# A change to a kernel

A Trainium2 kernel in raw Bass. Each change is traced through the code before it is run; then its result is given, and at the end why.

## The inputs

From the reference program:

~~~python
kernel_name = 'mk_seq_postln_d1_jaxref_r8_343fdb'
_drawn_inputs = setup_inputs
def setup_inputs(seed: int=0):
    np.random.seed(seed)
    _w = jnp.asarray
    def _L0_attn_setup():
        import jax, jax.numpy as jnp
        import numpy as np
        NUM_HEADS = 16
        HIDDEN = 128
        HEAD_DIM = HIDDEN // NUM_HEADS
        B, L = (2, 256)
        key = jax.random.key(seed)
        ks = jax.random.split(key, 5)
        scale = 1.0 / np.sqrt(HIDDEN)
        return {'x': jax.random.normal(ks[0], (B, L, HIDDEN), dtype=jnp.float32), 'Wq': jax.random.normal(ks[1], (HIDDEN, HIDDEN), dtype=jnp.float32) * scale, 'Wk': jax.random.normal(ks[2], (HIDDEN, HIDDEN), dtype=jnp.float32) * scale, 'Wv': jax.random.normal(ks[3], (HIDDEN, HIDDEN), dtype=jnp.float32) * scale, 'Wo': jax.random.normal(ks[4], (HIDDEN, HIDDEN), dtype=jnp.float32) * scale}
    _L0_attn_in = _L0_attn_setup()
    def _L0_ffn_setup():
        import jax, jax.numpy as jnp
        import numpy as np
        B, L, D = (2, 128, 128)
        HID, E, K = (256, 8, 2)
        key = jax.random.key(seed)
        ks = jax.random.split(key, 4)
        std = 0.02
        return {'x': jax.random.normal(ks[0], (B, L, D), dtype=jnp.float32), 'router_scale': jnp.ones((D,), dtype=jnp.float32), 'router_w': jax.random.normal(ks[1], (D, E), dtype=jnp.float32) * std, 'gating_w': jax.random.normal(ks[2], (E, 2, HID, D), dtype=jnp.float32) * std, 'linear_w': jax.random.normal(ks[3], (E, HID, D), dtype=jnp.float32) * std, 'per_expert_scale': jnp.ones((E,), dtype=jnp.float32)}
    _L0_ffn_in = _L0_ffn_setup()
    _d = {'L0_attn_x': _L0_attn_in['x'], 'L0_attn_Wq': _L0_attn_in['Wq'], 'L0_attn_Wk': _L0_attn_in['Wk'], 'L0_attn_Wv': _L0_attn_in['Wv'], 'L0_attn_Wo': _L0_attn_in['Wo'], 'L0_ffn_router_scale': _L0_ffn_in['router_scale'], 'L0_ffn_router_w': _L0_ffn_in['router_w'], 'L0_ffn_gating_w': _L0_ffn_in['gating_w'], 'L0_ffn_linear_w': _L0_ffn_in['linear_w'], 'L0_ffn_per_expert_scale': _L0_ffn_in['per_expert_scale']}
    _x0 = _d['L0_attn_x']
    _d['L0_attn_x'] = jax.random.normal(jax.random.fold_in(jax.random.key(seed), 1), (1, 2048, 128), dtype=_x0.dtype)
    del _x0
    return _d
def setup_inputs(seed=0):
    import zlib
    import numpy as np
    out = dict(_drawn_inputs(seed))
    spreads = {'L0_ffn_router_scale': (1.0, 0.6), 'L0_ffn_per_expert_scale': (1.0, 0.6)}
    factors = {'L0_attn_Wq': 3.459,
     'L0_ffn_router_w': 8.0,
     'L0_ffn_gating_w': 8.0,
     'L0_ffn_linear_w': 8.0}
    for name, (base, spread) in spreads.items():
        noise = np.random.default_rng([zlib.crc32(name.encode()), seed]).standard_normal(out[name].shape)
        drawn = base * np.exp(spread * noise) if base else spread * noise
        out[name] = jnp.asarray(drawn.astype(out[name].dtype))
    for name, factor in factors.items():
        out[name] = (out[name] * factor).astype(out[name].dtype)
    return out
~~~

## The kernel

This version passes the check below. Parts that the changes do not touch are left out, as marked.

~~~python
from contextlib import ExitStack
import concourse.bass as bass
from concourse import mybir
from concourse.alu_op_type import AluOpType as ALU
F32 = mybir.dt.float32
F32R = mybir.dt.float32r
I32 = mybir.dt.int32
U32 = mybir.dt.uint32
ACT = mybir.ActivationFunctionType
AX = mybir.AxisListType
P = 128
D = 128
T = 2048
CHUNKS = T // P
GROUP = 4
GROUPS = CHUNKS // GROUP
PAIR = 2
PAIRS = CHUNKS // PAIR
PE_PAIRS = (3, 5, 6, 7)
POOL_PAIRS = (1, 2, 4)
V_PAIR = PAIRS - 1
H, HD = 16, 8
HE = HD + 1
KV = H * HE * HD
HEADS = [(0, 6), (6, 12), (12, 16)]
E, K, HID = 8, 2, 256
HB = HID // P
REGION = T + P
SPARE = E * REGION
BUFS = 8
FULL = T * K // P
TILES = FULL + E - 1
ROUNDS, REST = divmod(TILES, BUFS)
NSPARE = TILES - FULL
PADS = E + NSPARE
ROW = D + 2
LN_EPS, RMS_EPS, DEN_MIN = 1e-5, 1e-6, 1e-6
BELOW = -3.0e38
CONST = {}
_at = 0
for _name, _n in (("tri", P), ("stri", P), ("ident", P), ("ones", P), ("block", H * HE), ("desc", GROUP * E),
                  ("tok", K * GROUP), ("ebase", E), ("tile", TILES), ("half", GROUP), ("pad", PADS)):
    CONST[_name] = (_at, _at + _n)
    _at += _n
NCONST = _at
class Steps:
    def __init__(self, eng, sem):
        self.eng, self.sem, self.base, self.n = eng, sem, 0, 0
    def start(self, base):
        self.base, self.n = base, 0
    def ready(self, last=0):
        self.eng.wait_ge(self.sem, self.base + self.n - last)
    def did(self, ins):
        ins.then_inc(self.sem, 1)
        self.n += 1
    def chain(self, ins):
        self.did(ins)
        self.ready()
def build(nc, xT, x, wqkv, wo, rw, rscale, pes, gate_w, lin_w, consts, out):
    zbuf = nc.dram_tensor("zbuf", (SPARE + NSPARE * P, ROW), F32, kind="Internal").ap()
    both = nc.dram_tensor("both", (K * T + PADS * P, D), F32, kind="Internal").ap()
    with ExitStack() as ctx:
        def sb(name, shape, dt=F32):
            return ctx.enter_context(nc.sbuf_tensor(name, shape, dt))
        def bank(name, shape):
            return ctx.enter_context(nc.psum_tensor(name, shape, F32))
        def sem(name):
            return ctx.enter_context(nc.semaphore(name))
        C = sb("C", [P, NCONST])
        def const(name):
            a, b = CONST[name]
            return C[:, a:b]
        w_qkv = sb("w_qkv", [P, 3 * D])
        w_o = sb("w_o", [P, D])
# ... lines 75 to 118 left out
        R = {n: sb("r_" + n, [P, GROUP, E]) for n in names}
# ... lines 120 to 139 left out
        skip = sb("skip", [P, E])
        past = sb("past", [1, TILES, E])
        pskip = sb("pskip", [1, TILES, E])
        te_f = sb("te_f", [1, TILES])
        tr_f = sb("tr_f", [1, TILES])
        tr_g = sb("tr_g", [1, TILES])
        te_g = sb("te_g", [1, TILES])
        tile_e = sb("tile_e", [1, TILES], I32)
        tile_r = sb("tile_r", [1, TILES], I32)
        zin = sb("zin", [P, BUFS, ROW])
        zin_hi = sb("zin_hi", [P, 2, P], F32R)
        zin_lo = sb("zin_lo", [P, 2, P], F32R)
        gelu = sb("gelu", [P, 2, HID])
        act = sb("act", [P, 2, HID])
        actT = sb("actT", [P, 2, HB, P])
        yout = sb("yout", [P, BUFS, D])
        zall = sb("zall", [P, CHUNKS, D])
        pl = sb("pl", [P, CHUNKS, K, D])
# ... lines 158 to 163 left out
        B = [bank(f"bank{i}", [P, 512]) for i in range(8)]
# ... lines 165 to 231 left out
        padded = sem("padded")
        zin_loaded = [sem(f"zin_loaded{j}") for j in range(BUFS)]
        zinTp_done = sem("zinTp_done")
        w_hi_done = sem("w_hi_done")
# ... lines 236 to 243 left out
        yp_done = sem("yp_done")
        yout_done = sem("yout_done")
        placed = [sem(f"placed{j}") for j in range(BUFS)]
        pl_loaded = [sem(f"pl_loaded{g}") for g in range(PAIRS)]
        s1_done = sem("s1_done")
# ... lines 249 to 257 left out
        res_v_done = sem("res_v_done")
        stored = sem("stored")
        pads_done = sem("pads_done")
        scatter_go = sem("scatter_go")
        dve_steps = sem("dve_steps")
        def is_last(g):
            return isinstance(g, int) and g == GROUPS - 1
        def has_own(g):
            return isinstance(g, int) and g == GROUPS - 2
        def rows_of(g):
            return rows2 if has_own(g) else rows
        def slot_of(g):
            return slot2 if has_own(g) else slot
        def wait_for_rows(eng, g):
            if not has_own(g):
                eng.wait_ge(scattered, 16 * (K * GROUP * (g - 1 if is_last(g) else g) + 1))
        def total_of(g):
            c = slice(PAIR * g, PAIR * g + PAIR)
            return sum_ps[g].rearrange("p (c d) -> p c d", d=D) if g in PE_PAIRS else s2[:, c, :]
        def exists(g, m):
            return not isinstance(g, int) or 0 <= GROUP * g + m < CHUNKS
        def groups(eng, step, start=lambda g: None):
            for m in range(-2, 2):
                step(0, m, None)
            for m in range(2, 6):
                step(0, m, None)
            with eng.Fori(1, GROUPS - 1) as g:
                start(g)
                for m in range(2, 6):
                    step(g, m, m - 2)
            start(GROUPS - 1)
            for m in range(2, 6):
                step(GROUPS - 1, m, m - 2)
        def at(k):
            return slice(k, k + 1) if isinstance(k, int) else bass.ds(k, 1)
        def after(eng, signal, count):
            if not (isinstance(count, int) and count <= 0):
                eng.wait_ge(signal, count)
        def tiles(eng, *stages):
            def step(k, n, rounds=0):
                for lag, stage in stages:
                    if not isinstance(k, int) or 0 <= k - lag < TILES:
                        stage(k - lag, (n - lag) % BUFS, rounds + (n - lag) // BUFS)
            for k in range(REST):
                step(k, k)
            with eng.Fori(0, ROUNDS) as i:
                for b in range(BUFS):
                    step(BUFS * i + (REST + b), REST + b, i)
            for k in range(TILES, TILES + max(lag for lag, _ in stages)):
                step(k, k)
        block = ctx.enter_context(nc.Block())
        @block.sync
        def _(sp):
            sp.dma_start(w_qkv[:, :], wqkv).then_inc(w_loaded, 16)
            for j in range(GROUP):
                sp.dma_start(xTs[:, j, :], xT[:, j * P:(j + 1) * P]).then_inc(xT_loaded[j], 16)
                if j == 0:
                    sp.dma_start(C[:, :], consts).then_inc(c_loaded, 16)
            sp.dma_start(w_o[:, :], wo).then_inc(wr_loaded, 16)
            sp.dma_start(w_rs[:, :], rscale).then_inc(z_saved, 16)
            sp.dma_start(pes_b[:, :], pes).then_inc(wr_loaded, 16)
            sp.dma_start(xs[:, :, :], x.rearrange("(c p) d -> p c d", p=P)).then_inc(x_loaded, 16)
            def save_z(g):
                if is_last(g):
                    sp.wait_ge(z_done, GROUP * g + GROUP // 2)
                    sp.wait_ge(v_z_done, GROUP // 2)
                else:
                    sp.wait_ge(z_done, GROUP * g + GROUP)
                sp.dma_start(zall[:, bass.ds(GROUP * g, GROUP), :], zs[:, :, :]).then_inc(z_saved, 16)
            def load(g):
                for j in range(GROUP):
                    n = GROUP * g + j
                    sp.wait_ge(qkv_done, n - GROUP + 1)
                    sp.dma_start(xTs[:, j, :], xT[:, bass.ds(n * P, P)]).then_inc(xT_loaded[j], 16)
                if not isinstance(g, int):
                    save_z(g - 2)
            load(1)
            for i in range(GROUP):
                e = slice(i * E // GROUP, (i + 1) * E // GROUP)
                sp.dma_start(w_g[:, e, :], gate_w.rearrange("p (e h) -> p e h", e=E)[:, e, :])\
                  .then_inc(wg_loaded[i], 16)
            sp.dma_start(w_l[:, :], lin_w).then_inc(wl_loaded, 16)
            with sp.Fori(2, GROUPS) as g:
                load(g)
            save_z(GROUPS - 2)
            save_z(GROUPS - 1)
            sp.wait_ge(cnt_done, 1)
            sp.wait_ge(pads_done, 1)
            end = sp.alloc_register("rows_end")
            for e in range(E):
                sp.reg_load(end, cnt_i[0:1, e:e + 1])
                at = sp.snap(end, min_val=0, max_val=SPARE - P)
                sp.dma_start(zbuf[bass.ds(at, P), :], pads[:, e, :]).then_inc(padded, 16)
            sp.dma_start(zbuf[SPARE:, :].rearrange("(b p) r -> p b r", p=P), pads[:, E:, :]).then_inc(padded, 16)
            sp.wait_ge(table_done, 1)
            first_rows = []
            for b in range(BUFS):
                row = sp.alloc_register(f"tile_row{b}")
                sp.reg_load(row, tile_r[0:1, b:b + 1])
                first_rows.append(sp.snap(row, min_val=0, max_val=SPARE + (NSPARE - 1) * P))
            sp.wait_ge(padded, 16 * (E + 1))
            sp.wait_ge(scattered, 16 * (K * (CHUNKS - GROUP) + 1))
            sp.wait_ge(scattered2, 16 * K * GROUP)
            for b in range(BUFS):
                sp.dma_start(zin[:, b, :], zbuf[bass.ds(first_rows[b], P), :]).then_inc(zin_loaded[b], 16)
            with sp.Fori(1, ROUNDS) as i:
                for b in range(BUFS):
                    k = BUFS * i + b
                    sp.reg_load(row, tile_r[0:1, bass.ds(k, 1)])
                    at = sp.snap(row, min_val=0, max_val=SPARE + (NSPARE - 1) * P)
                    sp.wait_ge(placed[b], 16 * i)
                    sp.dma_start(zin[:, b, :], zbuf[bass.ds(at, P), :]).then_inc(zin_loaded[b], 16)
            for k in range(BUFS * ROUNDS, TILES):
                b = k % BUFS
                sp.reg_load(row, tile_r[0:1, k:k + 1])
                at_row = sp.snap(row, min_val=0, max_val=SPARE + (NSPARE - 1) * P)
                sp.wait_ge(placed[b], 16 * ROUNDS)
                sp.dma_start(zin[:, b, :], zbuf[bass.ds(at_row, P), :]).then_inc(zin_loaded[b], 16)
            for b in range(BUFS):
                sp.wait_ge(placed[b], 16 * (ROUNDS + (b < REST)))
            for g in range(PAIRS):
                a = K * g * PAIR * P
                sp.dma_start(pl[:, g * PAIR:(g + 1) * PAIR, :, :].rearrange("p c k d -> p c (k d)"),
                             both[a:a + K * PAIR * P, :].rearrange("(c p k) d -> p c (k d)", p=P, k=K))\
                  .then_inc(pl_loaded[g], 16)
            for g in range(PAIRS):
                if g == V_PAIR:
                    sp.wait_ge(res_v_done, PAIR)
                else:
                    sp.wait_ge(res_done, PAIR * (g + 1))
                sp.dma_start(out[g * PAIR * P:(g + 1) * PAIR * P, :].rearrange("(c p) d -> p c d", p=P),
                             res[:, g * PAIR:(g + 1) * PAIR, :]).then_inc(stored, 16)
            sp.wait_ge(stored, 16 * PAIRS)
        @block.gpsimd
        def _(pool):
            pool.dma_start(w_r0[:, :], rw).then_inc(scattered, 16)
            pool.memset(v1[:, :, :], 1.0).then_inc(pool_set_up, 1)
            pool.memset(pads[:, :, :], 0.0).then_inc(pool_set_up, 1)
            pool.wait_ge(c_loaded, 16)
            pool.wait_ge(pool_set_up, 2)
            pool.tensor_copy(pads[:, :, D + 1].bitcast(I32), const("pad"))\
                .then_inc(pads_done, 1)
            def outer(g, m):
                n, s = GROUP * g + m, m % GROUP
                pool.wait_ge(phi_done, n + 1)
                after(pool, pre_done, 3 * (n - GROUP + 1))
                a = v1[:, s, :].rearrange("p (h e) -> p h e", e=HE).unsqueeze(3).to_broadcast([P, H, HE, HD])
                b = qk[:, s, D:2 * D].rearrange("p (h d) -> p h d", d=HD).unsqueeze(2).to_broadcast([P, H, HE, HD])
                pool.tensor_tensor(kv[:, s, :].rearrange("p (h e d) -> p h e d", e=HE, d=HD), a, b,
                                   ALU.mult).then_inc(kv_done, 1)
            def norm_pow(g):
                pool.wait_ge(vare_done, g + 1)
                pool.tensor_tensor(rstd[:, :], vare[:, :], const("half"), ALU.pow).then_inc(rstd_done, 1)
            def rms_pow(g):
                pool.wait_ge(zsqe_done, g + 1)
                pool.tensor_tensor(rrms[:, :], zsqe[:, :], const("half"), ALU.pow).then_inc(rrms_done, 1)
            def scatter(g, part=range(GROUP), of_rank=range(K)):
                pool.wait_ge(route_done, g + 1)
                for j in part:
                    pool.wait_ge(rows_done, GROUP * g + j + 1)
                    for r in of_rank:
                        c = r * GROUP + j
                        pool.indirect_dma_start(
                            zbuf, bass.IndirectOffsetOnAxis(ap=slot_of(g)[:, c:c + 1].bitcast(U32), axis=0),
                            rows_of(g)[:, j, r, :], None)\
                            .then_inc(scattered2 if has_own(g) else scattered, 16)
            def step(g, m, route):
                if route == 0:
                    if g >= 2:
                        scatter(g - 2, (0,))
                    norm_pow(g - 1)
                if route == 2:
                    rms_pow(g - 1)
                if exists(g, m + 2):
                    outer(g, m + 2)
                if route == 0 and g >= 2:
                    scatter(g - 2, (1,))
                if route == 2 and g >= 2:
                    scatter(g - 2, (2, 3))
            for m in range(-2, 2):
                step(0, m, None)
            for g in range(GROUPS):
                for m in range(2, 6):
                    step(g, m, m - 2 if g else None)
            last = GROUPS - 1
            norm_pow(last)
            scatter(last - 1, (0,), (0,))
            rms_pow(last)
            scatter(last - 1, (0,), (1,))
            scatter(last - 1, (1, 2, 3))
            scatter(last)
            def place(k, b):
                pool.wait_ge(yout_done, k + 1)
                pool.sem_inc(scatter_go, 1)
                pool.indirect_dma_start(
                    both, bass.IndirectOffsetOnAxis(ap=zin[:, b, D + 1:D + 2].bitcast(U32), axis=0),
                    yout[:, b, :], None).then_inc(placed[b], 16)
            with pool.Fori(0, ROUNDS) as i:
                for b in range(BUFS):
                    place(BUFS * i + b, b)
            for k in range(BUFS * ROUNDS, TILES):
                place(k, k % BUFS)
            def power(g):
                c = slice(PAIR * g, PAIR * g + PAIR)
                pool.wait_ge(fvar_done, g + 1)
                pool.tensor_tensor(frs[:, c], fvar[:, c], const("half")[:, 0:PAIR], ALU.pow).then_inc(frs_done, 1)
            def add(g):
                c = slice(PAIR * g, PAIR * g + PAIR)
                pool.wait_ge(pl_loaded[g], 16)
                pool.tensor_tensor(s1[:, c, :], pl[:, c, 0, :], pl[:, c, 1, :], ALU.add).then_inc(s1_done, 1)
            for g in range(PAIRS + 2):
                if g in POOL_PAIRS:
                    add(g)
                if g >= 2:
                    power(g - 2)
        @block.tensor
        def _(pe):
            def project(g, m):
                n = GROUP * g + m
                pe.wait_ge(xT_loaded[m % GROUP], 16 * (g + m // GROUP + 1))
                after(pe, act_in, 3 * n)
                pe.matmul(qkv_ps[:, 0:3 * D], xTs[:, m % GROUP, :], w_qkv[:, :], start=True, stop=True)\
                  .then_inc(qkv_done, 1)
            def prefix(g, m):
                n, s = GROUP * g + m, m % GROUP
                pe.wait_ge(phi_done, n + 1)
                after(pe, oT_done, n - 1)
                pe.transpose(qT_ps, qk[:, s, 0:D], const("ident")).then_inc(qTp_done, 1)
                pe.wait_ge(kv_done, n + 1)
                for b, (h0, h1) in enumerate(HEADS):
                    after(pe, pre_used, 3 * (n - 1) + b + 1 if not isinstance(g, int) or n else 0)
                    c0, c1 = h0 * HE * HD, h1 * HE * HD
                    pe.matmul(pre_ps[b][:, 0:c1 - c0], const("tri"), kv[:, s, c0:c1], start=True, stop=True)\
                      .then_inc(pre_done, 1)
            def state(g, m):
                n, s = GROUP * g + m, m % GROUP
                pe.wait_ge(state_used, n + 1)
                pe.matmul(state_ps, qk[:, s, D:2 * D], v1[:, s, :], start=False, stop=False,
                          skip_group_check=True).then_inc(state_done, 1)
                pe.wait_ge(qT_done, n + 1)
# ... lines 498 to 500 left out
            def turn_o(g, m):
                n = GROUP * g + m
                pe.wait_ge(o_done, n + 1)
                pe.wait_ge(qT_done, n + 2 if exists(g, m + 1) else CHUNKS)
                pe.transpose(oT_ps, o[:, m % 2, :], const("ident")).then_inc(oTp_done, 1)
            def put_out(g, m):
                n = GROUP * g + m
                after(pe, y_used, n)
                pe.matmul(y_ps, const("ident"), xs[:, at(n), :].rearrange("p c d -> p (c d)"),
                          start=True, stop=False)
                pe.wait_ge(oT_done, n + 1)
                pe.matmul(y_ps, oT[:, m % 2, :], w_o[:, :], start=False, stop=True).then_inc(y_done, 1)
            def turn_z(g):
                pe.wait_ge(z_done, GROUP * g + GROUP)
                for i in range(GROUP):
                    t = pe.transpose(turn_ps[:, i * P:(i + 1) * P], zs[:, i, :], const("ident"))
                t.then_inc(zTp_done, 1)
            def logits(g):
                pe.wait_ge(zT_done, g + 1)
                for i in range(GROUP):
                    t = pe.matmul(lg_ps[:, E * i:E * i + E], zT[:, i, :], w_r[:, :], start=True, stop=True)
                t.then_inc(lg_done, 1)
            def turn_last_z():
                pe.wait_ge(z_done, CHUNKS - GROUP // 2)
                for i in range(GROUP // 2):
                    t = pe.transpose(turn_ps[:, i * P:(i + 1) * P], zs[:, i, :], const("ident"))
                t.then_inc(zTp_done, 1)
                pe.wait_ge(v_z_done, GROUP // 2)
                pe.wait_ge(act_in, 3 * CHUNKS)
                for i in range(GROUP // 2, GROUP):
                    t = pe.transpose(qkv_ps[:, i * P:(i + 1) * P], zs[:, i, :], const("ident"))
                t.then_inc(zTp_done, 1)
            def last_logits():
                for i in range(GROUP):
                    if i % (GROUP // 2) == 0:
                        pe.wait_ge(zT_done, GROUPS + i // (GROUP // 2))
                    t = pe.matmul(lg_ps[:, E * i:E * i + E], zT[:, i, :], w_r[:, :], start=True, stop=True)
                t.then_inc(lg_done, 1)
            def ranks(g):
                pe.wait_ge(ind_done, g + 1)
                flat = R["ind"][:, :, :].rearrange("p c e -> p (c e)")
                n = GROUP * E
                pe.matmul(rank_ps[:, 0:n], const("stri"), flat, start=True, stop=True).then_inc(rank_done, 1)
                pe.matmul(rank_ps[:, n:2 * n], const("ones"), flat, start=True, stop=True).then_inc(rank_done, 1)
            def clear_state():
                pe.wait_ge(c_loaded, 16)
                pe.wait_ge(set_up, 1)
                pe.matmul(state_ps, zero[:, 0:P], zero[:, :], start=True, stop=False, skip_group_check=True)\
                  .then_inc(state_zero, 1)
            pe.wait_ge(w_loaded, 16)
            def step(g, m, route):
                if route == 2:
                    if exists(g, m - 1):
                        prefix(g, m - 1)
                    if exists(g, m + 2):
                        project(g, m + 2)
                    pe.wait_ge(qT_done, GROUP * g + m if exists(g, m - 1) else CHUNKS)
                    turn_z(g - 1)
                    if exists(g, m - 1):
                        state(g, m - 1)
                    pe.wait_ge(y_used, GROUP * g + m - 2 if exists(g, m - 3) else CHUNKS)
                    logits(g - 1)
                    if exists(g, m - 2):
                        turn_o(g, m - 2)
                        pe.wait_ge(lgs_done, g)
                        put_out(g, m - 2)
                    return
                first = isinstance(g, int) and g == 0 and m == 1
                if exists(g, m + 2) and not first:
                    project(g, m + 2)
                if isinstance(g, int) and g == 0 and m == -1:
                    clear_state()
                if exists(g, m - 1):
                    prefix(g, m - 1)
                if first:
                    project(g, m + 2)
                if exists(g, m - 2):
                    turn_o(g, m - 2)
                if route == 3 and exists(g, m - 1):
                    pe.wait_ge(inter_used, GROUP * g + m - 1)
                    ranks(g - 1)
                    pe.wait_ge(rank_used, g)
                if exists(g, m - 1):
                    state(g, m - 1)
                if exists(g, m - 2):
                    if isinstance(g, int) and g == 0 and m == 2:
                        pe.wait_ge(set_up, 3)
                        pe.wait_ge(wr_loaded, 32)
                        pe.wait_ge(x_loaded, 16)
                    put_out(g, m - 2)
                if route == 3 and not exists(g, m - 1):
                    ranks(g - 1)
            groups(pe, step)
            last = GROUPS - 1
            turn_last_z()
            last_logits()
            ranks(last)
            expert = [pe.alloc_register(f"expert{b}") for b in range(4)]
            def look_up(k, b):
                pe.reg_load(expert[b % 4], tile_e[0:1, at(k)])
            def expert_of(b):
                return pe.snap(expert[b % 4], min_val=0, max_val=E - 1)
            def turn_in(k, b, rnd):
                pe.wait_ge(zin_loaded[b], 16 * (rnd + 1))
                pe.transpose(zinT_ps[b % 2][:, 0:P], zin[:, b, 0:D], const("ident")).then_inc(zinTp_done, 1)
            def gates(k, b, rnd):
                e = expert_of(b)
                hi, lo = w_hi[:, bass.ds(e, 1), :], w_lo[:, bass.ds(e, 1), :]
                hi, lo = (w.rearrange("p e h -> p (e h)") for w in (hi, lo))
                pe.wait_ge(zin_lo_done, k + 1)
                g = gate_ps[b % 2][:, :]
                pe.matmul(g, zin_hi[:, b % 2, :], hi, start=True, stop=False)
                pe.matmul(g, zin_hi[:, b % 2, :], lo, start=False, stop=False)
                pe.matmul(g, zin_lo[:, b % 2, :], hi, start=False, stop=True).then_inc(gate_done, 1)
                if not isinstance(k, int) or k + 1 < TILES:
                    look_up(k + 1, b + 1)
            def output(k, b, rnd):
                e = expert_of(b)
                pe.wait_ge(actT_done, k + 1)
                for h in range(HB):
                    mm = pe.matmul(yout_ps[b % 2][:, 0:D], actT[:, b % 2, h, :],
                                   w_l[:, bass.ds(e * (HB * D) + h * D, D)], start=(h == 0), stop=(h == HB - 1))
                mm.then_inc(yp_done, 1)
            def turn_act(k, b, rnd):
                pe.wait_ge(act_done, k + 1)
                for h in range(HB):
                    mm = pe.transpose(actT_ps[b % 2][:, h * P:(h + 1) * P], act[:, b % 2, h * P:(h + 1) * P],
                                      const("ident"))
                mm.then_inc(actTp_done, 1)
            pe.wait_ge(w_lo_done, E)
            pe.wait_ge(wl_loaded, 16)
            pe.wait_ge(table_done, 1)
            pe.wait_ge(route_done, GROUPS)
            look_up(0, 0)
            tiles(pe, (0, turn_in), (1, gates), (3, output), (2, turn_act))
            pe.wait_ge(z_saved, 16 * (GROUPS + 1))
            pe.wait_ge(yout_done, TILES)
            for g in PE_PAIRS:
                c = slice(PAIR * g, PAIR * g + PAIR)
                pe.matmul(sum_ps[g], const("ident"), zall[:, c, :].rearrange("p c d -> p (c d)"),
                          start=True, stop=False)
            for g in PE_PAIRS:
                c = slice(PAIR * g, PAIR * g + PAIR)
                pe.wait_ge(pl_loaded[g], 16)
                pe.matmul(sum_ps[g], const("ident"), pl[:, c, 0, :], start=False, stop=False)
                pe.matmul(sum_ps[g], const("ident"), pl[:, c, 1, :], start=False, stop=True).then_inc(sum_done, 1)
        @block.scalar
        def _(ac):
            def inputs(g, m):
                n = GROUP * g + m
                ac.wait_ge(qkv_done, n + 1)
                after(ac, phi_done, n - 1)
                ac.activation(eqk[:, m % 2, :], qkv_ps[:, 0:2 * D], ACT.Exp).then_inc(act_in, 1)
                ac.activation(rqk[:, m % 2, :], qkv_ps[:, 0:2 * D], ACT.Relu).then_inc(act_in, 1)
                after(ac, state_done, n - GROUP + 1)
                after(ac, kv_done, n - GROUP + 1)
                ac.activation(v1[:, m % GROUP, :].rearrange("p (h e) -> p h e", e=HE)[:, :, 0:HD],
                              qkv_ps[:, 2 * D:3 * D].rearrange("p (h d) -> p h d", d=HD),
                              ACT.Copy).then_inc(act_in, 1)
            def copy_qT(g, m):
                n = GROUP * g + m
                ac.wait_ge(qTp_done, n + 1)
                after(ac, inter_done, n - 1)
                ac.copy(qT[:, m % 2, :], qT_ps).then_inc(qT_done, 1)
            def copy_oT(g, m):
                n = GROUP * g + m
                ac.wait_ge(oTp_done, n + 1)
                after(ac, y_done, n - 1)
                ac.copy(oT[:, m % 2, :], oT_ps).then_inc(oT_done, 1)
            def copy_y(g, m, aside):
                n, s = GROUP * g + m, m % GROUP
                ac.wait_ge(y_done, n + 1)
                after(ac, negm_done, g + m // GROUP)
                ac.activation(y[:, GROUP if aside else s, :], y_ps, ACT.Identity,
                              accum_out=ysum[:, s:s + 1]).then_inc(y_used, 1)
            def spread(g, chunks=range(GROUP)):
                ac.wait_ge(negm_done, g + 2 if is_last(g) and GROUP - 1 in chunks else g + 1)
                after(ac, y_moved, g)
                for i in chunks:
                    after(ac, ssq_done, GROUP * g + i)
                    ac.activation(junk[:, 0, :], y[:, i, :], ACT.Square, bias=negm[:, i:i + 1],
                                  accum_out=ssq[:, i:i + 1]).then_inc(ssq_done, 1)
            def normalise(g, chunks=range(GROUP)):
                ac.wait_ge(shift_done, g + 1)
                ac.wait_ge(rstd_done, g + 1)
                after(ac, rows_done, GROUP * g)
                ac.wait_ge(z_saved, 16 * (g + 1))
                for i in chunks:
                    ac.activation(zs[:, i, :], y[:, i, :], ACT.Identity, bias=shift[:, i:i + 1],
                                  scale=rstd[:, i:i + 1]).then_inc(z_done, 1)
            def move_y(g):
                ac.wait_ge(z_done, GROUP * g + GROUP)
                ac.wait_ge(y_used, GROUP * g + GROUP + 1)
                ac.copy(y[:, 0, :], y[:, GROUP, :]).then_inc(y_moved, 1)
            def squares(g, chunks=range(GROUP)):
                for i in chunks:
                    ac.wait_ge(z_done, GROUP * g + i + 1)
                    after(ac, zsq_done, GROUP * g + i)
                    ac.activation(junk[:, 1, :], zs[:, i, :], ACT.Square,
                                  accum_out=zsq[:, i:i + 1]).then_inc(zsq_done, 1)
            def copy_zT(g):
                ac.wait_ge(zTp_done, g + 1)
                ac.copy(zT[:, :, :].rearrange("p c t -> p (c t)"), turn_ps[:, :]).then_inc(zT_done, 1)
            def copy_last_zT():
                for half, turned in enumerate((turn_ps, qkv_ps)):
                    chunks = slice(half * GROUP // 2, (half + 1) * GROUP // 2)
                    ac.wait_ge(zTp_done, GROUPS + half)
                    ac.copy(zT[:, chunks, :].rearrange("p c t -> p (c t)"),
                            turned[:, chunks.start * P:chunks.stop * P]).then_inc(zT_done, 1)
            def copy_logits(g):
                ac.wait_ge(lg_done, g + 1)
                ac.copy(lgs[:, :, :].rearrange("p c e -> p (c e)"), lg_ps).then_inc(lgs_done, 1)
            def fill_rows(g):
                if is_last(g):
                    ac.wait_ge(v_z_done, GROUP // 2)
                wait_for_rows(ac, g)
                for i in range(GROUP):
                    ac.activation(rows_of(g)[:, i, :, 0:D], zs[:, i, :].unsqueeze(1).to_broadcast([P, K, D]),
                                  ACT.Copy).then_inc(rows_done, 1)
            def exp_logits(g):
                ac.wait_ge(dlog_done, g + 1)
                ac.activation(R["elog"][:, :, :], R["dlog"][:, :, :], ACT.Exp).then_inc(elog_done, 1)
            def split_weights(i):
                ac.wait_ge(wg_loaded[i], 16)
                for e in range(i * E // GROUP, (i + 1) * E // GROUP):
                    ac.copy(w_hi[:, e, :], w_g[:, e, :]).then_inc(w_hi_done, 1)
            ac.preload_act_table_set("exp_and_others")
            ac.wait_ge(pool_set_up, 1)
            def step(g, m, route):
                if route == 1:
                    if exists(g, m - 1):
                        copy_qT(g, m - 1)
                    if exists(g, m - 2):
                        copy_oT(g, m - 2)
                    normalise(g - 1)
                    if exists(g, m - 3):
                        move_y(g - 1)
                    if exists(g, m + 2):
                        inputs(g, m + 2)
                elif route == 2:
                    if exists(g, m - 1):
                        copy_qT(g, m - 1)
                    squares(g - 1)
                    copy_zT(g - 1)
                    if exists(g, m + 2):
                        inputs(g, m + 2)
                    copy_logits(g - 1)
                    if exists(g, m - 2):
                        copy_oT(g, m - 2)
                else:
                    if exists(g, m + 2):
                        inputs(g, m + 2)
                    if exists(g, m - 1):
                        copy_qT(g, m - 1)
                    if exists(g, m - 2):
                        copy_oT(g, m - 2)
                if route == 0:
                    spread(g - 1)
                if route == 3 and is_last(g):
                    spread(g, (2,))
                if exists(g, m - 2):
                    copy_y(g, m - 2, route == 0)
                if route == 2:
                    if is_last(g):
                        fill_rows(g - 1)
                    exp_logits(g - 1)
                    if is_last(g):
                        spread(g, (0, 1))
                if route == 3:
                    if is_last(g):
                        spread(g, (3,))
                    else:
                        fill_rows(g - 1)
                if isinstance(g, int) and g == 0 and m >= 2:
                    split_weights(m - 2)
            groups(ac, step)
            last = GROUPS - 1
            ahead = range(GROUP // 2)
# ... lines 779 to 784 left out
            fill_rows(last)
            def split_zin(k, b, rnd):
                ac.wait_ge(zinTp_done, k + 1)
                ac.copy(zin_hi[:, b % 2, :], zinT_ps[b % 2][:, 0:P]).then_inc(zin_hi_done, 1)
            def gelu_gate(k, b, rnd):
                ac.wait_ge(gate_done, k + 1)
                ac.activation(gelu[:, b % 2, :], gate_ps[b % 2][:, 0:HID], ACT.Gelu_apprx_tanh).then_inc(gelu_done, 1)
            def copy_actT(k, b, rnd):
                ac.wait_ge(actTp_done, k + 1)
                ac.copy(actT[:, b % 2, :, :].rearrange("p h t -> p (h t)"), actT_ps[b % 2][:, 0:HID])\
                  .then_inc(actT_done, 1)
            tiles(ac, (0, split_zin), (1, gelu_gate), (2, copy_actT))
            for g in range(V_PAIR):
                ac.wait_ge(fshift_done, g + 1)
# ... lines 799 to 804 left out
        def _(ve):
# ... lines 806 to 815 left out
            def heads(t, n=H):
                return t.rearrange("p (h e) -> p h e", e=HE)
            def features(g, m):
                n, s = GROUP * g + m, m % GROUP
                ve.wait_ge(act_in, 3 * (n + 1))
                after(ve, state_done, n - GROUP + 1)
                after(ve, kv_done, n - GROUP + 1)
                ve.scalar_tensor_tensor(out=qk[:, s, :], in0=eqk[:, m % 2, :], scalar=1.0, in1=rqk[:, m % 2, :],
                                        op0=ALU.min, op1=ALU.add).then_inc(phi_done, 1)
            def mask_state(g, m):
                n = GROUP * g + m
                if isinstance(g, int) and n < 1:
                    ve.wait_ge(state_zero, 1)
                else:
                    ve.wait_ge(state_done, n)
                after(ve, inter_done, n - 1)
                ve.tensor_tensor(state_m[:, m % 2, :], state_ps, const("block"), ALU.mult).then_inc(state_used, 1)
            def attend(g, m, between):
# ... lines 834 to 861 left out
                ve.wait_ge(inter_used, n + 1)
                ve.tensor_scalar(den[:, :], heads(num2[:, :])[:, :, HD], DEN_MIN, None, ALU.max).then_inc(den_done, 1)
                between(6)
                ve.wait_ge(den_done, n + 1)
# ... lines 866 to 872 left out
            def by_token(t):
                return t.unsqueeze(2).to_broadcast([P, GROUP, E])
            def by_rank(t):
                return t.unsqueeze(1).to_broadcast([P, K, GROUP, E])
            def tt(out, a, b, op, last=0):
                st.ready(last)
                st.did(ve.tensor_tensor(out, a, b, op))
            def ts(out, a, s1, s2, op0, op1=None, last=0):
                st.ready(last)
                st.did(ve.tensor_scalar(out, a, s1, s2, op0) if op1 is None else
                       ve.tensor_scalar(out, a, s1, s2, op0, op1))
            def reduce(out, a, op, last=0):
                st.ready(last)
                st.did(ve.tensor_reduce(out, a, AX.X, op))
            def inverse(out, a, last=0):
                st.ready(last)
                st.did(ve.reciprocal(out, a))
            def copy(out, a, last=0):
                st.ready(last)
                st.did(ve.tensor_copy(out, a))
            desc = const("desc").rearrange("p (c e) -> p c e", e=E)
            A = {n: t[:, :, :] for n, t in R.items()} | {n: t[:, :] for n, t in R1.items()}
            rank_of, tot_of = rank[:, 0], rank[:, 1]
            def mean(g, a, b):
                ve.wait_ge(y_used, GROUP * g + b)
                ve.tensor_scalar(negm[:, a:b], ysum[:, a:b], -1.0 / D, None, ALU.mult).then_inc(negm_done, 1)
# ... lines 899 to 909 left out
            def choose(g, i):
# ... lines 911 to 921 left out
                if i == 4:
                    reduce(A["m1"], A["logit"], ALU.max)
                    tt(A["eq1"], A["logit"], by_token(A["m1"]), ALU.is_equal)
                if i == 5:
                    tt(A["key1"], A["eq1"], desc, ALU.mult)
                    reduce(A["k1"], A["key1"], ALU.max)
                if i == 6:
                    tt(A["ind1"], desc, by_token(A["k1"]), ALU.is_equal)
# ... lines 930 to 933 left out
                if i == 7:
                    reduce(A["m2"], A["rest"], ALU.max)
                    tt(A["eq2"], A["rest"], by_token(A["m2"]), ALU.is_equal)
                if i == 8:
                    tt(A["key2"], A["eq2"], desc, ALU.mult)
                    reduce(A["k2"], A["key2"], ALU.max)
                    tt(A["ind2"], desc, by_token(A["k2"]), ALU.is_equal)
                    st.ready()
# ... lines 942 to 987 left out
            def normalise_behind():
                ve.wait_ge(shift_done, GROUPS)
                ve.wait_ge(rows_done, CHUNKS - GROUP)
                ve.wait_ge(z_saved, 16 * GROUPS)
                for i in behind:
                    ve.tensor_scalar(zs[:, i, :], y[:, i, :], rstd[:, i:i + 1], shift[:, i:i + 1], ALU.mult,
                                     ALU.add).then_inc(v_z_done, 1)
            def squares_behind():
                for i in behind:
                    ve.wait_ge(v_z_done, i - GROUP // 2 + 1)
                    if i > GROUP // 2:
                        ve.wait_ge(v_zsq_done, i - GROUP // 2)
                    ve.scalar_tensor_tensor(out=junk[:, 0, :], in0=zs[:, i, :], scalar=1.0, in1=zs[:, i, :],
                                            op0=ALU.mult, op1=ALU.mult,
                                            accum_out=zsq[:, i:i + 1]).then_inc(v_zsq_done, 1)
            parts = (mean_and_variance, lambda g, i: None, choose, weigh_and_place)
            def step(g, m, route):
                def between(i):
                    if route == 2 and i == 5 and is_last(g):
                        mean(g, 0, GROUP - 1)
                    if route is not None:
                        parts[route](g - 1, i)
                if route == 0 and (not isinstance(g, int) or g > 1):
                    ve.wait_ge(route_done, g - 1)
                if exists(g, m - 1):
                    attend(g, m - 1, between)
                else:
                    if exists(g, m + 2):
                        features(g, m + 2)
                    if isinstance(g, int) and g == 0 and m == 0:
                        mask_state(0, 0)
                    for i in range(9):
                        if route == 3 and i == 2:
                            mean(g, GROUP - 1, GROUP)
                        if route == 3 and i == 5:
                            mean_and_variance(g, 4)
                        if route == 3 and i == 8:
                            mean_and_variance(g, 8)
                            normalise_behind()
                        between(i)
            ROUTE_STEPS = 12 + 21
            groups(ve, step, lambda g: st.start(lead + ROUTE_STEPS * (g - 1)))
            assert st.n == ROUTE_STEPS, st.n
            last = GROUPS - 1
# ... lines 1032 to 1043 left out
            st.chain(ve.tensor_scalar(nt_s[:, :], nt_i[:, :], P.bit_length() - 1, None, ALU.arith_shift_right))
            st.chain(ve.tensor_copy(ntile[:, :], nt_s[:, :]))
            cum = ntile
            for by, nxt in ((1, cumA), (2, cumB), (4, cumC)):
                st.did(ve.tensor_copy(nxt[:, 0:by], cum[:, 0:by]))
                st.chain(ve.tensor_tensor(nxt[:, by:E], cum[:, by:E], cum[:, 0:E - by], ALU.add))
                cum = nxt
            st.chain(ve.tensor_scalar(skip[:, :], ntile[:, :], float(-P), float(REGION), ALU.mult, ALU.add))
            a, b = CONST["tile"]
            num_t = C[0:1, a:b]
            tt(past[:, :, :], cum[0:1, :].unsqueeze(1).to_broadcast([1, TILES, E]),
               num_t.unsqueeze(2).to_broadcast([1, TILES, E]), ALU.is_le)
            st.ready()
            tt(pskip[:, :, :], past[:, :, :], skip[0:1, :].unsqueeze(1).to_broadcast([1, TILES, E]), ALU.mult)
            st.ready()
            st.chain(ve.tensor_reduce(te_f[:, :], past[:, :, :], AX.X, ALU.add))
            st.chain(ve.tensor_reduce(tr_f[:, :], pskip[:, :, :], AX.X, ALU.add))
            st.chain(ve.tensor_scalar(te_g[:, :], te_f[:, :], float(E - 1), None, ALU.min))
            st.chain(ve.tensor_copy(tile_e[:, :], te_g[:, :]))
            st.chain(ve.scalar_tensor_tensor(out=tr_g[:, :], in0=num_t, scalar=float(P), in1=tr_f[:, :],
                                             op0=ALU.mult, op1=ALU.add))
            ve.tensor_copy(tile_r[:, :], tr_g[:, :]).then_inc(table_done, 1)
            ve.wait_ge(table_done, 1)
            ve.wait_ge(w_hi_done, E)
            for e in range(E):
                ve.tensor_tensor(w_lo[:, e, :], w_g[:, e, :], w_hi[:, e, :].bitcast(F32),
                                 ALU.subtract).then_inc(w_lo_done, 1)
            def rest_zin(k, b, rnd):
                ve.wait_ge(zin_hi_done, k + 1)
                ve.tensor_tensor(zin_lo[:, b % 2, :], zinT_ps[b % 2][:, 0:P], zin_hi[:, b % 2, :].bitcast(F32),
                                 ALU.subtract).then_inc(zin_lo_done, 1)
            def activate(k, b, rnd):
                ve.wait_ge(gelu_done, k + 1)
                ve.scalar_tensor_tensor(out=act[:, b % 2, :], in0=gelu[:, b % 2, :], scalar=zin[:, b, D:D + 1],
                                        in1=gate_ps[b % 2][:, HID:2 * HID], op0=ALU.mult, op1=ALU.mult)\
                  .then_inc(act_done, 1)
            def take(k, b, rnd):
                ve.wait_ge(yp_done, k + 1)
                ve.tensor_copy(yout[:, b, :], yout_ps[b % 2][:, 0:D]).then_inc(yout_done, 1)
            tiles(ve, (0, rest_zin), (3, take), (1, activate))
            ve.wait_ge(z_saved, 16 * (GROUPS + 1))
            def total(g):
                c = slice(PAIR * g, PAIR * g + PAIR)
                if g in POOL_PAIRS:
                    ve.wait_ge(s1_done, POOL_PAIRS.index(g) + 1)
                else:
                    ve.wait_ge(pl_loaded[g], 16)
                    ve.tensor_tensor(s1[:, c, :], pl[:, c, 0, :], pl[:, c, 1, :], ALU.add).then_inc(s1v_done, 1)
                    ve.wait_ge(s1v_done, sum(h not in PE_PAIRS + POOL_PAIRS for h in range(g + 1)))
                ve.tensor_tensor(s2[:, c, :], s1[:, c, :], zall[:, c, :], ALU.add).then_inc(s2_done, 1)
            def statistics(g):
                if g in PE_PAIRS:
                    ve.wait_ge(sum_done, PE_PAIRS.index(g) + 1)
                else:
                    ve.wait_ge(s2_done, sum(h not in PE_PAIRS for h in range(g + 1)))
                for j in range(PAIR):
                    ve.bn_stats(fstat[:, PAIR * g + j, :], total_of(g)[:, j, :]).then_inc(fstat_done, 1)
            def aggregate(g):
                ve.wait_ge(fstat_done, PAIR * (g + 1))
                for i in range(PAIR * g, PAIR * g + PAIR):
                    ve.bn_aggr(fmv[:, i, :], fstat[:, i, :]).then_inc(fmv_done, 1)
            def variances(g):
                c = slice(PAIR * g, PAIR * g + PAIR)
                ve.wait_ge(fmv_done, PAIR * (g + 1))
                ve.tensor_scalar(fvar[:, c], fmv[:, c, 1], LN_EPS, None, ALU.add).then_inc(fvar_done, 1)
            def shifts(g):
                c = slice(PAIR * g, PAIR * g + PAIR)
                ve.wait_ge(frs_done, g + 1)
                ve.scalar_tensor_tensor(out=fshift[:, c], in0=fmv[:, c, 0], scalar=-1.0, in1=frs[:, c],
                                        op0=ALU.mult, op1=ALU.mult).then_inc(fshift_done, 1)
            for g in range(PAIRS + 2):
                if g < PAIRS and g not in PE_PAIRS:
                    total(g)
                if 1 <= g <= PAIRS:
                    aggregate(g - 1)
                if g < PAIRS:
                    statistics(g)
                if 1 <= g <= PAIRS:
                    variances(g - 1)
# ... lines 1123 to 1129 left out
def constants():
    import numpy as np
    c = np.zeros((P, NCONST), np.float32)
    i = np.arange(P)
    def put(name, v):
        a, b = CONST[name]
        c[:, a:b] = v
# ... lines 1137 to 1141 left out
    put("desc", np.tile(E - np.arange(E), GROUP)[None, :])
    put("tok", K * i[:, None] + (np.arange(K)[:, None] + K * P * np.arange(GROUP)[None, :]).reshape(1, -1))
    put("ebase", (np.arange(E) * REGION)[None, :])
    put("tile", np.arange(TILES)[None, :])
    put("half", -0.5)
    put("pad", K * T + i[:, None] + P * np.arange(PADS)[None, :])
    return c
def kernel(**inputs):
    import numpy as np
    import concourse.bacc as bacc
    from concourse.bass_utils import run_bass_kernel_spmd
    a = {k: np.asarray(v) for k, v in inputs.items()}
# ... lines 1154 to 1169 left out
    args = [nc.dram_tensor("in_" + k, v.shape, F32, kind="ExternalInput").ap() for k, v in arrays.items()]
    out = nc.dram_tensor("out_0", (T, D), F32, kind="ExternalOutput").ap()
    build(nc, *args, out)
    r = run_bass_kernel_spmd(nc, [{"in_" + k: v for k, v in arrays.items()}], core_ids=[0])
    return r.results[0]["out_0"].reshape(1, T, D)
~~~

## The check

Each version is built for the chip and then run in the instruction-level simulator with its race detector on. The run must end, and the outputs must be finite and agree with the reference within bounds. A version can fail by a data race, a semaphore race, a deadlock, NaN or inf, wrong values, a read of memory that it has not written, or a refusal by the build. The simulator fills memory that was never written with NaN and refuses most reads of bytes that still belong to an earlier tile. The race detector takes semaphore waits and drains, with what follows from them, as order. Queue order serves between TensorE's matmuls and transposes, except in the row-tile case below; on another engine it does not order a compute instruction's write after an earlier compute instruction's read, whatever the distance. It also counts as data races, when nothing orders them, two engines on one PSUM bank and 32-partition quadrant, reads included; two matmuls from different row tiles of one tiling mode into one bank and quadrant; and two Pool instructions in which different Q7 cores both read or both write the same 16 partitions, the cores being counted from each operand's start partition. A wait on an engine's compute instruction covers its earlier compute instructions. Most reads of SBUF or PSUM bytes last written under another tensor's name are refused, padding included.

## Change 1, to the kernel above

~~~diff
--- before.py
+++ after.py
@@ -294,17 +294,12 @@
             if not (isinstance(count, int) and count <= 0):
                 eng.wait_ge(signal, count)
         def tiles(eng, *stages):
-            def step(k, n, rounds=0):
+            def step(k):
                 for lag, stage in stages:
-                    if not isinstance(k, int) or 0 <= k - lag < TILES:
-                        stage(k - lag, (n - lag) % BUFS, rounds + (n - lag) // BUFS)
-            for k in range(REST):
-                step(k, k)
-            with eng.Fori(0, ROUNDS) as i:
-                for b in range(BUFS):
-                    step(BUFS * i + (REST + b), REST + b, i)
-            for k in range(TILES, TILES + max(lag for lag, _ in stages)):
-                step(k, k)
+                    if 0 <= k - lag < TILES:
+                        stage(k - lag, (k - lag) % BUFS, (k - lag) // BUFS)
+            for k in range(TILES + max(lag for lag, _ in stages)):
+                step(k)
         block = ctx.enter_context(nc.Block())
         @block.sync
         def _(sp):
@@ -360,18 +355,11 @@
             sp.wait_ge(scattered2, 16 * K * GROUP)
             for b in range(BUFS):
                 sp.dma_start(zin[:, b, :], zbuf[bass.ds(first_rows[b], P), :]).then_inc(zin_loaded[b], 16)
-            with sp.Fori(1, ROUNDS) as i:
-                for b in range(BUFS):
-                    k = BUFS * i + b
-                    sp.reg_load(row, tile_r[0:1, bass.ds(k, 1)])
-                    at = sp.snap(row, min_val=0, max_val=SPARE + (NSPARE - 1) * P)
-                    sp.wait_ge(placed[b], 16 * i)
-                    sp.dma_start(zin[:, b, :], zbuf[bass.ds(at, P), :]).then_inc(zin_loaded[b], 16)
-            for k in range(BUFS * ROUNDS, TILES):
-                b = k % BUFS
+            for k in range(BUFS, TILES):
+                rnd, b = divmod(k, BUFS)
                 sp.reg_load(row, tile_r[0:1, k:k + 1])
                 at_row = sp.snap(row, min_val=0, max_val=SPARE + (NSPARE - 1) * P)
-                sp.wait_ge(placed[b], 16 * ROUNDS)
+                sp.wait_ge(placed[b], 16 * rnd)
                 sp.dma_start(zin[:, b, :], zbuf[bass.ds(at_row, P), :]).then_inc(zin_loaded[b], 16)
             for b in range(BUFS):
                 sp.wait_ge(placed[b], 16 * (ROUNDS + (b < REST)))
@@ -452,10 +440,7 @@
                 pool.indirect_dma_start(
                     both, bass.IndirectOffsetOnAxis(ap=zin[:, b, D + 1:D + 2].bitcast(U32), axis=0),
                     yout[:, b, :], None).then_inc(placed[b], 16)
-            with pool.Fori(0, ROUNDS) as i:
-                for b in range(BUFS):
-                    place(BUFS * i + b, b)
-            for k in range(BUFS * ROUNDS, TILES):
+            for k in range(TILES):
                 place(k, k % BUFS)
             def power(g):
                 c = slice(PAIR * g, PAIR * g + PAIR)
@@ -595,11 +580,11 @@
             turn_last_z()
             last_logits()
             ranks(last)
-            expert = [pe.alloc_register(f"expert{b}") for b in range(4)]
+            expert = [pe.alloc_register(f"expert{b}") for b in range(BUFS)]
             def look_up(k, b):
-                pe.reg_load(expert[b % 4], tile_e[0:1, at(k)])
+                pe.reg_load(expert[b % BUFS], tile_e[0:1, k:k + 1])
             def expert_of(b):
-                return pe.snap(expert[b % 4], min_val=0, max_val=E - 1)
+                return pe.snap(expert[b % BUFS], min_val=0, max_val=E - 1)
             def turn_in(k, b, rnd):
                 pe.wait_ge(zin_loaded[b], 16 * (rnd + 1))
                 pe.transpose(zinT_ps[b % 2][:, 0:P], zin[:, b, 0:D], const("ident")).then_inc(zinTp_done, 1)
@@ -612,11 +597,13 @@
                 pe.matmul(g, zin_hi[:, b % 2, :], hi, start=True, stop=False)
                 pe.matmul(g, zin_hi[:, b % 2, :], lo, start=False, stop=False)
                 pe.matmul(g, zin_lo[:, b % 2, :], hi, start=False, stop=True).then_inc(gate_done, 1)
-                if not isinstance(k, int) or k + 1 < TILES:
+                if k + 1 < TILES:
                     look_up(k + 1, b + 1)
             def output(k, b, rnd):
                 e = expert_of(b)
                 pe.wait_ge(actT_done, k + 1)
+                if k >= 2:
+                    pe.wait_ge(yout_done, k - 1)
                 for h in range(HB):
                     mm = pe.matmul(yout_ps[b % 2][:, 0:D], actT[:, b % 2, h, :],
                                    w_l[:, bass.ds(e * (HB * D) + h * D, D)], start=(h == 0), stop=(h == HB - 1))
@@ -632,7 +619,7 @@
             pe.wait_ge(table_done, 1)
             pe.wait_ge(route_done, GROUPS)
             look_up(0, 0)
-            tiles(pe, (0, turn_in), (1, gates), (3, output), (2, turn_act))
+            tiles(pe, (0, turn_in), (1, gates), (4, output), (2, turn_act))
             pe.wait_ge(z_saved, 16 * (GROUPS + 1))
             pe.wait_ge(yout_done, TILES)
             for g in PE_PAIRS:
@@ -1080,7 +1067,7 @@
             def take(k, b, rnd):
                 ve.wait_ge(yp_done, k + 1)
                 ve.tensor_copy(yout[:, b, :], yout_ps[b % 2][:, 0:D]).then_inc(yout_done, 1)
-            tiles(ve, (0, rest_zin), (3, take), (1, activate))
+            tiles(ve, (0, rest_zin), (4, take), (1, activate))
             ve.wait_ge(z_saved, 16 * (GROUPS + 1))
             def total(g):
                 c = slice(PAIR * g, PAIR * g + PAIR)
~~~

### Trace

1. The diff, hunk by hunk.
 - `tiles`: the prologue, `Fori` and epilogue become one Python loop over `TILES + max lag`, passing `(k - lag) % BUFS` and `(k - lag) // BUFS`.
 - SP: the loads of `zin` for tiles 8 and up are unrolled. They use `tile_r`, `row`, `placed[b]` and `zin_loaded[b]`.
 - Pool: `place` is unrolled over `range(TILES)`.
 - PE: `expert` grows from 4 registers to 8, and `look_up` uses `k:k+1`.
 - PE: the guard in `gates` becomes a plain `k + 1 < TILES`.
 - PE: `output` gains `pe.wait_ge(yout_done, k - 1)` for k >= 2.
 - PE: the lag of `output` goes from 3 to 4.
 - DVE: the lag of `take` goes from 3 to 4.

2. Trip counts. FULL = 2048*2/128 = 32, TILES = 39, ROUNDS = 4, REST = 7. The old loop covered steps 0..6, then 7..38, then the tail. The new one covers 0..42 on PE and DVE and 0..40 on ACT (lags 0, 1, 2). Each stage runs for tiles 0..38 once. Tile 0 gets (0, 0), tile 20 gets b 4, round 2, and tile 38 gets b 6, round 4. The old body's `(n - lag) % BUFS` gives the same pairs. Every `k` is now an int, so `k:k+1` and the bare comparisons are legal. `ac` also uses `tiles`, and its stages only compute with `k` and `b`.

3. SP loads. Tiles 0..7 use `first_rows`. Then k = 8 gives rnd 1, b 0 and waits `placed[0] >= 16`, which place(0) supplies. k = 20 waits `placed[4] >= 32`, from place(4) and place(12). k = 38 waits `placed[6] >= 64`, from tiles 6, 14, 22 and 30. The final waits ask for 80 on b < 7 and 64 on b = 7; tiles 0..38 give five placements for b 0..6 and four for b 7. Could two DMAs in flight share a semaphore? place(k+8) waits for take(k+8), whose chain runs through load(k+8), which waited for the full count of place(k). The same chain separates two loads on one `zin_loaded[b]`. Neither semaphore has overlapping increments.

4. Names. Inside the SP function `at` is a local holding a snap value, and nothing there calls it as a function. `row` is the last register made by the `BUFS` loop and stays in scope. In PE, `at` is still the outer helper, used by `put_out`. Each new `snap(row)` follows its own `reg_load`, so no value is stale.

5. Expert registers. At PE step s the order is turn_in(s), gates(s-1), output(s-4), turn_act(s-2). gates(s-1) ends with look_up(s) into register s % 8. output(s-4) then reads register (s-4) % 8. Would four registers have clashed? Yes, s % 4 equals (s-4) % 4, but eight keep them apart: at s = 4, look_up(4) writes register 4 and output(0) reads register 0. At s = 42, output(38) reads register 6, and nothing loads after look_up(38). b = 7 gives look_up(k+1, 8), register 0, which matches tile k+1 having b = 0. Register 0 was last needed by output(k-7), at step k-3, before this lookup at step k+1. The lifetime fits.

6. `actT`, two slots. Is slot k%2 overwritten by copy_actT(k+2) before output(k) has read it? copy_actT(k+2) waits `actTp_done >= k+3`, raised by turn_act(k+2) at PE step k+4. In that step the tuple order puts output(k) before turn_act(k+2). The Trainium skill's TensorE page says matmuls start and complete in program order, so the increment covers output(k)'s reads. Numbers: copy_actT(2) waits 3, and turn_act(2) follows output(0) in step 4. This is the last slack available, and it holds.

7. `actT_ps`, two banks. turn_act(k+2) writes the bank that copy_actT(k) reads. output(k), just before it on PE, waited `actT_done >= k+1`. Steps 2 and 3 have no output before turn_act(0) and turn_act(1). Those are first uses of the two banks in this phase; earlier ACT and DVE users are covered because gates waited for `zin_lo_done`, behind both engines' routing work. The aliases to earlier phase names lie in omitted lines, but that order covers all instructions ahead of it.

8. `yout_ps`, two banks. output(k) needs take(k-2) finished. The new wait asks `yout_done >= k-1`, exactly take(k-2): output(2) waits 1, output(20) waits 19, output(38) waits 37. For k = 0 and 1 the banks are first used in this phase, behind the order of step 7. The reader, take(k), waits `yp_done >= k+1`.

9. Can the new wait hang? output(k) sits at PE step k+4; take(k-2) sits at DVE step k+2 and needs output(k-2), at PE step k+2. Ahead of it on DVE are rest_zin(k+2), needing turn_in(k+2) at PE step k+2 through split_zin(k+2), and activate(k), needing gates(k) at PE step k+1 through gelu_gate(k). On ACT, copy_actT(k) in step k+2 needs turn_act(k), PE step k+2, whose activate(k) sits at DVE step k+1. All suppliers precede step k+4.

10. DVE order in step s: rest_zin(s), take(s-4), activate(s-1). take(s-4) waits output(s-4) at PE step s, which follows gates(s-1). gates(s-1) needs rest_zin(s-1), a step earlier on DVE. output(s-4) needs copy_actT(s-4), ACT step s-2. No demand points back at activate(s-1). At the end, step 42 runs output(38) then take(38), whose 39th increment satisfies the later `yout_done, TILES`.

11. `gate_ps`, `gelu`, `act`: gates(k) waits rest_zin(k) at DVE step k, after activate(k-2) in step k-1. That releases the gate bank and gelu slot. activate(k) depends on gates(k), which follows turn_act(k-2) on PE, releasing the act slot. `zinT_ps`: turn_in(k) follows gates(k-2), which waited for rest_zin(k-2) and, through it, split_zin(k-2). `zin_hi` and `zin_lo` are rewritten only after zinTp of k, behind gates(k-2).

12. `zin` and `yout`, eight slots. The longer lag delays release by one step: turn_in(8) at step 8 needs place(0), which needs take(0) at DVE step 4. Eight slots suffice. load(k+8) overwrites zin[b] after placed, hence after take(k), which follows activate(k), and after output(k), which follows turn_in(k). take(k+8) rewrites yout[b] behind that load. Pool's `place` keeps the wait k+1, counts 1 to 39.

13. After the tiles, `sum_ps` matmuls wait `yout_done, TILES`. take(38) covers every activate, and output(38) waited for copy_actT(38), so DVE and ACT have left the banks.

14. Weighing. No fault was found. The riskiest new access is copy_actT(k+2) overwriting the slot that output(k) now reads a step later; the order `(4, output), (2, turn_act)` with `ac.wait_ge(actTp_done, k + 1)` closes it. The residual doubt is register handling in the build with more snaps, which no printed line shows failing. The forecast is a pass.

Verdict before the run: it passes the check (chance of passing: 90 in 100).

### Result

The version passed the check. It also gave the right result on a Trainium2 chip.

## Why change 1 passed

A near version failed with a data race:

~~~text
PsumBankConflict: PSUM bank conflict (core 0): PE WRITE(bank6) and the earlier DVE READ(bank6) both use PSUM bank 6, partitions 0-31, and nothing orders them: the earlier instruction is DVE instruction #476 and engine PE is only synchronized with DVE instructions through #475.
Prior Instruction I-4571 : DVE TensorCopy wait:S[yp_done]>=37 out=[dt.float32@yout_set+512:[[1024, 128], [1, 128]]] in=[dt.float32@bank6_set:[[512, 128], [1, 128]]]  update:S[yout_done]++1
[cut]
~~~

From that version to this one:

~~~diff
--- before.py
+++ after.py
@@ -603,4 +603,6 @@
                 e = expert_of(b)
                 pe.wait_ge(actT_done, k + 1)
+                if k >= 2:
+                    pe.wait_ge(yout_done, k - 1)
                 for h in range(HB):
                     mm = pe.matmul(yout_ps[b % 2][:, 0:D], actT[:, b % 2, h, :],
~~~

The weakest place is the tail of the two-slot `yout_ps`. `output(k)` overwrites the bank that `take(k-2)` reads, and the new `pe.wait_ge(yout_done, k - 1)` asks for exactly that take.

For most tiles, older waits already give this order. `gates(k+3)`, one stage ahead of `output(k)` in PE step k+4, waits for `rest_zin(k+3)`. That stands in DVE step k+3, behind `take(k-2)` in step k+2.

At the end the gates run out. `output(36)` and `output(37)` are still covered: `turn_act(37)` and `turn_act(38)` waited for `activate(37)` and `activate(38)`, which follow `take(34)` and `take(35)`. `output(38)`, in PE step 42, needs `take(36)`, in DVE step 40. PE's last older wait on DVE reaches only `activate(38)`, in step 39.

The near version lacked the wait. Its message names a TensorCopy with `yp_done` >= 37, which is `take(36)`, reading bank6, with PE synchronized one DVE instruction short (#475 is likely `activate(38)`). The PE write is likely `output(38)`.

With the old lag of 3, `take(36)` preceded `activate(38)` in DVE step 39, so `turn_act(38)` covered it. The rule, that one bank and quadrant used by two engines needs order, comes from the message and from the Trainium skill's PSUM page.

The trace in hindsight. Step 8 decided it: `output(38)` waits for 37, which is `take(36)`, the instruction in the near version's message. Step 8 did not ask where older waits would have been enough; only `output(38)` needs the new one. Step 14 names the `actT` slot as the riskiest access, while the near run shows the thin place was `yout_ps`. Step 7 left aliases to earlier phases' names in omitted lines; the pass settles that for the simulator, as it does step 14's doubt about register handling in the build. The right result on the chip is a separate run.

To carry over. When the lag of a stage pair in a software pipeline grows, recheck each two-slot PSUM release in the last steps, where the earlier stages that carried the order in passing have run out.
